# A change to a kernel

A Trainium2 kernel in Tile. Each change is traced through the code before it is run; then its result is given, and at the end why.

## The inputs

From the reference program:

~~~python
kernel_name = 'mk_sandwich_d1_jaxref_r4_72d827'
_drawn_inputs = setup_inputs
def setup_inputs(seed: int=0):
    np.random.seed(seed)
    _w = jnp.asarray
    def _L0_attn_setup():
        import jax, jax.numpy as jnp
        import numpy as np
        D_MODEL = 256
        NUM_HEADS = 16
        D_H = D_MODEL // NUM_HEADS
        BATCH, SEQ = (4, 512)
        key = jax.random.key(seed)
        kx, kq, kk, kv, ko = jax.random.split(key, 5)
        sigma = (2.0 / (D_MODEL + D_MODEL)) ** 0.5
        def trunc(k):
            return jax.random.truncated_normal(k, -3.0, 3.0, (D_MODEL, D_MODEL), dtype=jnp.float32) * sigma
        return {'x': jax.random.normal(kx, (BATCH, SEQ, D_MODEL), dtype=jnp.float32), 'Wq': trunc(kq), 'Wk': trunc(kk), 'Wv': trunc(kv), 'Wo': trunc(ko)}
    _L0_attn_in = _L0_attn_setup()
    def _L0_ffn_setup():
        import jax, jax.numpy as jnp
        import numpy as np
        ALPHA = 1.702
        LIMIT = 7.0
        TOP_K = 2
        key = jax.random.key(seed)
        ks = jax.random.split(key, 4)
        B, S, H, E, I = (2, 256, 256, 8, 512)
        return {'hidden_states': jax.random.normal(ks[0], (B, S, H), jnp.float32), 'router_weight': jax.random.normal(ks[1], (E, H), jnp.float32), 'router_bias': jnp.zeros((E,), jnp.float32), 'gate_up_proj': jax.random.normal(ks[2], (E, H, 2 * I), jnp.float32) * 0.02, 'gate_up_bias': jnp.zeros((E, 2 * I), jnp.float32), 'down_proj': jax.random.normal(ks[3], (E, I, H), jnp.float32) * 0.02, 'down_bias': jnp.zeros((E, H), jnp.float32)}
    _L0_ffn_in = _L0_ffn_setup()
    _d = {'L0_attn_x': _L0_attn_in['x'], 'L0_attn_Wq': _L0_attn_in['Wq'], 'L0_attn_Wk': _L0_attn_in['Wk'], 'L0_attn_Wv': _L0_attn_in['Wv'], 'L0_attn_Wo': _L0_attn_in['Wo'], 'L0_ffn_router_weight': _L0_ffn_in['router_weight'], 'L0_ffn_router_bias': _L0_ffn_in['router_bias'], 'L0_ffn_gate_up_proj': _L0_ffn_in['gate_up_proj'], 'L0_ffn_gate_up_bias': _L0_ffn_in['gate_up_bias'], 'L0_ffn_down_proj': _L0_ffn_in['down_proj'], 'L0_ffn_down_bias': _L0_ffn_in['down_bias']}
    _x0 = _d['L0_attn_x']
    _d['L0_attn_x'] = jax.random.normal(jax.random.fold_in(jax.random.key(seed), 1), (8, 1024, 256), dtype=_x0.dtype)
    del _x0
    return _d
def setup_inputs(seed=0):
    import zlib
    import numpy as np
    out = dict(_drawn_inputs(seed))
    spreads = {'L0_ffn_router_bias': (0.0, 0.486),
     'L0_ffn_gate_up_bias': (0.0, 0.1),
     'L0_ffn_down_bias': (0.0, 0.1)}
    factors = {}
    for name, (base, spread) in spreads.items():
        noise = np.random.default_rng([zlib.crc32(name.encode()), seed]).standard_normal(out[name].shape)
        drawn = base * np.exp(spread * noise) if base else spread * noise
        out[name] = jnp.asarray(drawn.astype(out[name].dtype))
    for name, factor in factors.items():
        out[name] = (out[name] * factor).astype(out[name].dtype)
    return out
~~~

## The kernel

This version passes the check below. Parts that the changes do not touch are left out, as marked.

~~~python
import itertools
from collections import deque
from contextlib import ExitStack
import concourse.bass as bass
import concourse.tile as tile
from concourse import mybir
from concourse.bass import ds, ts
from concourse.masks import make_identity
from concourse._compat import with_exitstack
F32 = mybir.dt.float32
AF = mybir.ActivationFunctionType
ALU = mybir.AluOpType
AX = mybir.AxisListType
PSUM = bass.MemoryType.PSUM
P = 128
EPS = 1e-5
NEG = -3.0e38
ALPHA = 1.702
LIMIT = 7.0
def lockstep(*gens):
    live = list(gens)
    while live:
        for g in list(live):
            if next(g, "end") == "end":
                live.remove(g)
# ... lines 26 to 41 left out
):
    nc = tc.nc
    B, S, D = x.shape
    H = 16
    DH = D // H
    HS = 32
    HG = P // HS
    NG = H // HG
    VS = DH + 1
    KT = D // P
    NB = S // P
    QC = 512
    NC = S // QC
    E = router_w.shape[0]
    FF = down.shape[1]
    FT = FF // P
    TB = 512
    NT = B * S // TB
    NTB = TB // P
    I32 = mybir.dt.int32
    TOPK = 2
    TS = 256
    TN = TS // P
    R = B * S + TS
    ROWS = E * R + TS
    NTILES = (B * S * TOPK - E) // TS + E
    const = ctx.enter_context(tc.tile_pool(name="const", bufs=1))
    small = ctx.enter_context(tc.tile_pool(name="small", bufs=4))
    dram = ctx.enter_context(tc.tile_pool(name="dram", bufs=1, space=bass.MemoryType.DRAM))
    x1_dram = [
        dram.tile([P, NTB, D], F32, tag=f"x1d{t}", name=f"x1d{t}") for t in range(NT)
    ]
    xs_dram = dram.tile([ROWS, D], F32, name="xsd")
    ys_dram = dram.tile([NTILES * TS, D], F32, name="ysd")
    bias_dram = dram.tile([E, P, 2 * FT + D], F32, name="biasd")
    x_t = x.rearrange("b (t n p) d -> (b t) p n d", p=P, n=NTB)
    out_t = out.rearrange("b (t n p) d -> (b t) p n d", p=P, n=NTB)
    ident = const.tile([P, P], F32, name="ident")
    make_identity(nc, ident)
    nhalf = const.tile([P, NTB], F32, name="nhalf")
    nc.gpsimd.memset(nhalf, -0.5)
    cmask = const.tile([P, QC], F32, name="cmask")
# ... lines 84 to 88 left out
    lower = const.tile([P, NTB, E, E], F32, name="lower")
# ... lines 90 to 94 left out
    upper = const.tile([P, NTB, E, E], F32, name="upper")
# ... lines 96 to 100 left out
    before = const.tile([P, P], F32, name="before")
# ... lines 102 to 106 left out
    ones = const.tile([P, P], F32, name="ones")
    nc.gpsimd.memset(ones, 1.0)
    region = const.tile([P, NTB, E], F32, name="region")
# ... lines 110 to 113 left out
    zeros = const.tile([P, TN, D], F32, name="zeros")
    nc.gpsimd.memset(zeros, 0.0)
    wT = {
        name: const.tile([P, KT, D], F32, name=f"w{name}T") for name in ("q", "k", "v", "o")
    }
    rwT = const.tile([P, KT, E], F32, name="rwT")
    rbias = const.tile([P, NTB, E], F32, name="rbias")
    slots = const.tile([P, NT, TOPK, NTB], I32, name="slots")
    is_r = const.tile([P, NT, TOPK, NTB, E], F32, name="is_r")
    chosen_w = const.tile([P, NT, TOPK, NTB], F32, name="chosen_w")
    count = const.tile([P, E], F32, name="count")
    nc.gpsimd.memset(count, 0.0)
    attn = ExitStack()
    xp = attn.enter_context(tc.tile_pool(name="xload", bufs=2))
    def load_x(b):
        xt = xp.tile([P, NB, D], F32, tag="x", name=f"x_{b}")
        for t in range(NB // NTB):
            nc.sync.dma_start(out=xt[:, ts(t, NTB), :], in_=x_t[b * (NB // NTB) + t])
        return xt
    xs = {0: load_x(0)}
    with tc.tile_pool(name="wprep", bufs=2) as wp, tc.tile_pool(
        name="wprep_ps", bufs=2, space=PSUM
    ) as wps:
        for name, w in (("q", wq), ("k", wk), ("v", wv), ("o", wo)):
            wr = wp.tile([P, KT, D], F32, tag="wr")
            nc.sync.dma_start(out=wr, in_=w.rearrange("(t p) i -> p t i", p=P))
            for kt in range(KT):
                ps = wps.tile([P, KT, P], F32, tag="wps")
# ... lines 142 to 148 left out
        rwr = wp.tile([E, D], F32, tag="rwr")
        nc.sync.dma_start(out=rwr, in_=router_w)
        ps = wps.tile([P, KT, E], F32, tag="wps")
        for kt in range(KT):
            nc.tensor.transpose(ps[:, kt, :], rwr[:, ts(kt, P)], ident[:E, :E])
        nc.vector.tensor_copy(rwT, ps)
        gubr = wp.tile([E * 2 * FT, P], F32, tag="gubr")
        nc.sync.dma_start(out=gubr, in_=gate_up_b.rearrange("e (c p) -> (e c) p", p=P))
        ps = wps.tile([P, E * 2 * FT], F32, tag="wps")
        nc.tensor.transpose(ps, gubr, ident[: E * 2 * FT, : E * 2 * FT])
        bias = wp.tile([P, E, 2 * FT + D], F32, tag="bias")
# ... lines 160 to 170 left out
    def ln_stats(src, nb):
        st = small.tile([P, NTB, 6], F32, tag="st", name="st")
        mv = small.tile([P, NTB, 2], F32, tag="mv", name="mv")
        for n in range(nb):
            nc.vector.bn_stats(st[:, n, :], src[:, n, :])
            nc.vector.bn_aggr(mv[:, n, :], st[:, n, :])
        ve = small.tile([P, NTB], F32, tag="ve", name="ve")
        nc.vector.tensor_scalar(
            ve[:, :nb], mv[:, :nb, 1:2].rearrange("p n c -> p (n c)"), EPS, None, ALU.add
        )
        rstd = small.tile([P, NTB], F32, tag="rstd", name="rstd")
        nc.gpsimd.tensor_tensor(rstd[:, :nb], ve[:, :nb], nhalf[:, :nb], ALU.pow)
        return mv, rstd
    def ln_apply(dst, src, mv, rstd, n):
        nc.vector.tensor_scalar(
            dst, src, mv[:, n, 0:1], rstd[:, n : n + 1], ALU.subtract, ALU.mult
        )
    with attn:
        ap1 = attn.enter_context(tc.tile_pool(name="attn1", bufs=1))
        ap2 = attn.enter_context(tc.tile_pool(name="attn2", bufs=2))
        ptp = attn.enter_context(tc.tile_pool(name="pt", bufs=3))
        ps_a = attn.enter_context(tc.tile_pool(name="ps_a", bufs=3, space=PSUM))
        ps_b = attn.enter_context(tc.tile_pool(name="ps_b", bufs=3, space=PSUM))
        ps_v = attn.enter_context(tc.tile_pool(name="ps_v", bufs=1, space=PSUM))
        ps_m = attn.enter_context(tc.tile_pool(name="ps_m", bufs=1, space=PSUM))
        NU = 3
        vps, qPs, kPs = [], [], []
        uns, xnTs = {}, {}
        for i in range(2):
            vp = ap1.tile([P, NB, H * VS + HS - VS], F32, name=f"vpad{i}")
            nc.gpsimd.memset(vp, 1.0)
            vps.append(vp)
        for i in range(NU):
            qPs.append(ap1.tile([P, S], F32, name=f"qP{i}"))
            kp = ap1.tile([P, S], F32, name=f"kP{i}")
            nc.gpsimd.memset(kp, 1.0)
            kPs.append(kp)
        def prep(b):
            xt = xs[b]
            xnT = ap1.tile([P, KT, S], F32, tag="xnT", name=f"xnT_{b}")
            xnTs[b] = xnT
            for t in range(NB // NTB):
                mv, rstd = ln_stats(xt[:, ts(t, NTB), :], NTB)
                yield
                xn = ap2.tile([P, NTB, D], F32, tag="xn", name=f"xn_{b}_{t}")
                for n in range(NTB):
                    ln_apply(xn[:, n, :], xt[:, t * NTB + n, :], mv, rstd, n)
                yield
                for kt in range(KT):
                    ps = ps_m.tile([P, NTB, P], F32, tag="m", name=f"xps_{b}_{t}_{kt}")
                    for n in range(NTB):
                        nc.tensor.transpose(ps[:, n, :], xn[:, n, ts(kt, P)], ident)
                    nc.scalar.copy(xnT[:, kt, ts(t, TB)], ps.rearrange("p n c -> p (n c)"))
                    yield
            for n2 in range(NB // 2):
                ps = ps_m.tile([P, 2, D], F32, tag="m", name=f"vps_{b}_{n2}")
                for k in range(2):
                    for kt in range(KT):
                        nc.tensor.matmul(
                            ps[:, k, :], lhsT=xnT[:, kt, ts(2 * n2 + k, P)], rhs=wT["v"][:, kt, :],
                            start=(kt == 0), stop=(kt == KT - 1),
                        )
                nc.scalar.copy(
                    vps[b % 2][:, ts(n2, 2), : H * VS].rearrange(
                        "p n (h c) -> p n h c", c=VS
                    )[:, :, :, :DH],
                    ps.rearrange("p n (h d) -> p n h d", d=DH),
                )
                yield
        def project(b):
            for g2 in range(NG // 2):
                for name in ("q", "k"):
                    un = ap1.tile([P, S], F32, tag=f"un{name}{g2}", name=f"un{name}_{b}_{g2}")
                    uns[b, g2, name] = un
                    for c in range(NC):
                        ps = ps_m.tile([P, QC], F32, tag="m", name=f"pj{name}_{b}_{g2}_{c}")
                        for kt in range(KT):
                            nc.tensor.matmul(
                                ps, lhsT=wT[name][:, kt, ts(g2, P)], rhs=xnTs[b][:, kt, ts(c, QC)],
                                start=(kt == 0), stop=(kt == KT - 1),
                            )
                        nc.scalar.copy(un[:, ts(c, QC)], ps)
                        yield
        def spread(u):
            b, g = divmod(u, NG)
            for name, dsts in (("q", qPs), ("k", kPs)):
                for hh in range(HG):
                    nc.sync.dma_start(
                        out=dsts[u % NU][ds(hh * HS, DH), :],
                        in_=uns[b, g // 2, name][ds((g % 2 * HG + hh) * DH, DH), :],
                    )
        A_TILES, B_TILES = [], []
# ... lines 263 to 267 left out
        def maxima_tiles(u):
            b, g = divmod(u, NG)
            qP, kP = qPs[u % NU], kPs[u % NU]
            mx = ap2.tile([P, HG, NB, NC], F32, tag="mx", name=f"mx_{u}")
            nc.gpsimd.memset(mx, NEG)
            def rows(c):
                n = QC // P
                nm = ap2.tile([P, HG, n], F32, tag="nm", name=f"nm_{u}_{c}")
                nc.vector.tensor_reduce(nm, mx[:, :, ts(c, n), :], AX.X, ALU.max, negate=True)
                yield
                ps = ps_m.tile([HG * n, P], F32, tag="m", name=f"nmps_{u}_{c}")
                nc.tensor.transpose(ps, nm.rearrange("p h i -> p (h i)"), ident)
                nmT = ap2.tile([HG * n, P], F32, tag="nmT", name=f"nmT_{u}_{c}")
                nc.vector.tensor_copy(nmT, ps)
                for hh in range(HG):
                    nc.sync.dma_start(
                        out=qP[hh * HS + DH : hh * HS + DH + 1, ts(c, QC)].rearrange(
                            "o (i q) -> o i q", q=P
                        ),
                        in_=nmT[ts(hh, n), :],
                    )
                yield
            left = {c: sum(i * P // QC == c for i, _, _ in A_TILES) for c in range(NC)}
            def head(k, hh):
                i, c, w = A_TILES[k]
                r = ds(hh * HS, DH)
                ps = ps_a.tile([P, QC], F32, tag="a", name=f"sa_{u}_{k}_{hh}")
                def scores():
                    nc.tensor.matmul(
                        ps[:, :w], lhsT=qP[r, ts(i, P)], rhs=kP[r, ds(c * QC, w)],
                        start=True, stop=True,
                    )
                def reduce():
                    m = mx[:, hh, i, c : c + 1]
                    if c == i * P // QC:
                        nc.vector.tensor_tensor_reduce(
                            out=ps[:, :w], in0=ps[:, :w], in1=cmask[:, QC - w :],
                            scale=1.0, scalar=NEG, op0=ALU.add, op1=ALU.max, accum_out=m,
                        )
                    else:
                        nc.vector.tensor_reduce(m, ps[:, :w], AX.X, ALU.max)
                return scores, reduce
            def done(k):
                c = A_TILES[k][0] * P // QC
                left[c] -= 1
                if not left[c]:
                    back.appendleft(rows(c))
            return head, done
        def values_tiles(u):
            b, g = divmod(u, NG)
            qP, kP, vp = qPs[u % NU], kPs[u % NU], vps[b % 2]
            state = {}
            def head(k, hh):
                c, j, off = B_TILES[k]
                if k not in state:
                    state[k] = ptp.tile([P, HG, QC], F32, tag="pT", name=f"pT_{u}_{k}")
                pT = state[k]
                r = ds(hh * HS, VS)
                ps = ps_b.tile([P, QC], F32, tag="b", name=f"sb_{u}_{k}_{hh}")
                def scores():
                    nc.tensor.matmul(
                        ps[:, off:], lhsT=kP[r, ts(j, P)], rhs=qP[r, ds(c * QC + off, QC - off)],
                        start=True, stop=True,
                    )
                def exps():
                    nc.scalar.activation(pT[:, hh, off:], ps[:, off:], AF.Exp)
                return scores, exps
            def masked(k):
                c, j, off = B_TILES[k]
                if j * P >= c * QC:
                    d = state[k][:, :, off : off + P]
                    nc.gpsimd.affine_select(
                        out=d, in_=d, compare_op=ALU.is_ge, fill=0.0,
                        base=0, pattern=[[0, HG], [1, P]], channel_multiplier=-1,
                    )
            def weighted(k):
                c, j, off = B_TILES[k]
                last = j == (c + 1) * QC // P - 1
                if j == 0:
                    state["av"] = ps_v.tile([P, QC], F32, tag="v", name=f"av_{u}_{c}")
                av, pT = state["av"], state.pop(k)
                for hh in range(HG):
                    nc.tensor.matmul(
                        av[ds(hh * HS, HS), off:],
                        lhsT=vp[:, j, ds((g * HG + hh) * VS, HS)],
                        rhs=pT[:, hh, off:],
                        start=(j == 0), stop=last,
                    )
                if last:
                    avs = ap2.tile([P, QC], F32, tag="avs", name=f"avs_{u}_{c}")
                    nc.scalar.copy(avs, av)
                    back.appendleft(normalize(u, c, avs))
            return head, masked, weighted
        a_toks = {}
        def normalize(u, c, avs):
            b, g = divmod(u, NG)
            n = QC // P
            if (b, c) not in a_toks:
                a_toks[b, c] = ap2.tile([P, n, H, DH], F32, tag=f"atok{c}", name=f"atok_{b}_{c}")
            a = a_toks[b, c]
            ps = ps_m.tile([P, n, P], F32, tag="m", name=f"avt_{u}_{c}")
            for i in range(n):
                nc.tensor.transpose(ps[:, i, :], avs[:, ts(i, P)], ident)
            ph = ps.rearrange("p i (h r) -> p i h r", r=HS)
            rec = ap2.tile([P, n, HG], F32, tag="rec", name=f"rec_{u}_{c}")
            nc.vector.reciprocal(rec, ph[:, :, :, DH : DH + 1].rearrange("p i h o -> p i (h o)"))
            nc.vector.tensor_tensor(
                a[:, :, ts(g, HG), :], ph[:, :, :, :DH],
                rec.unsqueeze(3).to_broadcast([P, n, HG, DH]), ALU.mult,
            )
            if g == NG - 1:
                back.appendleft(finish(b, c))
            yield
        def finish(b, c):
            a = a_toks.pop((b, c)).rearrange("p n h d -> p n (h d)")
            aT = ap2.tile([P, KT, QC], F32, tag="aT", name=f"aT_{b}_{c}")
            for kt in range(KT):
                ps = ps_m.tile([P, NTB, P], F32, tag="m", name=f"aps_{b}_{c}_{kt}")
                for n in range(NTB):
                    nc.tensor.transpose(ps[:, n, :], a[:, n, ts(kt, P)], ident)
                nc.scalar.copy(aT[:, kt, :], ps.rearrange("p n q -> p (n q)"))
                yield
            y = ap2.tile([P, NTB, D], F32, tag="y", name=f"y_{b}_{c}")
            for n2 in range(NTB // 2):
                ps = ps_m.tile([P, 2, D], F32, tag="m", name=f"yps_{b}_{c}_{n2}")
                for k in range(2):
                    for kt in range(KT):
                        nc.tensor.matmul(
                            ps[:, k, :], lhsT=aT[:, kt, ts(n2 * 2 + k, P)], rhs=wT["o"][:, kt, :],
                            start=(kt == 0), stop=(kt == KT - 1),
                        )
                nc.scalar.copy(y[:, ts(n2, 2), :], ps)
                yield
            mv, rstd = ln_stats(y, NTB)
            yield
            for n in range(NTB):
                ln_apply(y[:, n, :], y[:, n, :], mv, rstd, n)
            nc.gpsimd.tensor_tensor(y, y, xs[b][:, ts(c, NTB), :], ALU.add)
            nc.sync.dma_start(out=x1_dram[b * NC + c], in_=y)
            back.appendleft(route(b * NC + c, y))
            yield
        def route(t, x1):
            mv, rstd = ln_stats(x1, NTB)
            yield
            xn = ap2.tile([P, NTB, D], F32, tag="xn2", name=f"xn2_{t}")
            for n in range(NTB):
                ln_apply(xn[:, n, :], x1[:, n, :], mv, rstd, n)
            yield
            xT = ap1.tile([P, KT, TB], F32, tag="xT", name=f"xT_{t}")
            for kt in range(KT):
                ps = ps_m.tile([P, NTB, P], F32, tag="m", name=f"x2ps_{t}_{kt}")
                for n in range(NTB):
                    nc.tensor.transpose(ps[:, n, :], xn[:, n, ts(kt, P)], ident)
                nc.scalar.copy(xT[:, kt, :], ps.rearrange("p n c -> p (n c)"))
                yield
            lps = ps_m.tile([P, NTB, E], F32, tag="m", name=f"lps_{t}")
            for n in range(NTB):
                for kt in range(KT):
                    nc.tensor.matmul(
                        lps[:, n, :], lhsT=xT[:, kt, ts(n, P)], rhs=rwT[:, kt, :],
                        start=(kt == 0), stop=(kt == KT - 1),
                    )
            lg = ap2.tile([P, NTB, E], F32, tag="lg", name=f"lg_{t}")
            nc.vector.tensor_tensor(lg, lps, rbias, ALU.add)
            mx = small.tile([P, NTB], F32, tag="lmx", name="lmx")
            nc.vector.tensor_reduce(mx, lg, AX.X, ALU.max)
# ... lines 434 to 436 left out
            sc = ap2.tile([P, NTB, E], F32, tag="sc", name=f"sc_{t}")
# ... lines 438 to 440 left out
            yield
            sm = small.tile([P, NTB], F32, tag="lsm", name="lsm")
            nc.vector.tensor_reduce(sm, sc, AX.X, ALU.add)
            nc.vector.reciprocal(sm, sm)
            nc.vector.tensor_tensor(
                sc, sc, sm.unsqueeze(2).to_broadcast([P, NTB, E]), ALU.mult
            )
            rank = ap2.tile([P, NTB, E], F32, tag="rank", name=f"rank_{t}")
            s_j = sc.unsqueeze(2).to_broadcast([P, NTB, E, E])
            s_e = sc.unsqueeze(3).to_broadcast([P, NTB, E, E])
            gt = ap1.tile([P, NTB, E, E], F32, tag="gt", name=f"gt_{t}")
            ge = ap1.tile([P, NTB, E, E], F32, tag="ge", name=f"ge_{t}")
            nc.vector.tensor_tensor(gt, s_j, s_e, ALU.is_gt)
            nc.vector.tensor_tensor(ge, s_j, s_e, ALU.is_ge)
            nc.vector.tensor_tensor(gt, gt, upper, ALU.mult)
            nc.vector.tensor_tensor(ge, ge, lower, ALU.mult)
            nc.vector.tensor_tensor(ge, ge, gt, ALU.add)
            nc.vector.tensor_reduce(rank, ge, AX.X, ALU.add)
            yield
            chosen = ap2.tile([P, NTB, E], F32, tag="chosen", name=f"chosen_{t}")
            for r in range(TOPK):
                nc.vector.tensor_scalar(is_r[:, t, r], rank, float(r), None, ALU.is_equal)
            nc.vector.tensor_scalar(chosen, rank, float(TOPK), None, ALU.is_lt)
            cps = ps_m.tile([P, 2, NTB, E], F32, tag="m", name=f"cps_{t}")
            for k, m in enumerate((before, ones)):
                nc.tensor.matmul(
                    cps[:, k].rearrange("p n e -> p (n e)"), lhsT=m,
                    rhs=chosen.rearrange("p n e -> p (n e)"), start=True, stop=True,
                )
            slot = ap2.tile([P, NTB, E], F32, tag="slot", name=f"slot_{t}")
            nc.vector.tensor_tensor(slot, cps[:, 0], region, ALU.add)
            for n in range(NTB):
                nc.vector.tensor_tensor(slot[:, n, :], slot[:, n, :], count, ALU.add)
                nc.vector.tensor_tensor(count, count, cps[:, 1, n, :], ALU.add)
            yield
            for of, dst in ((slot, slots), (sc, chosen_w)):
                pick = ap2.tile([P, TOPK, NTB, E], F32, tag="pick", name=f"pick_{t}")
# ... lines 478 to 480 left out
                if dst is slots:
                    sf = ap2.tile([P, TOPK, NTB], F32, tag="sf", name=f"sf_{t}")
                    nc.vector.tensor_reduce(sf, pick, AX.X, ALU.add)
                    nc.vector.tensor_copy(slots[:, t], sf)
                else:
                    nc.vector.tensor_reduce(chosen_w[:, t], pick, AX.X, ALU.add)
            for n in range(NTB):
                for r in range(TOPK):
                    nc.gpsimd.indirect_dma_start(
                        out=xs_dram[:, :],
                        out_offset=bass.IndirectOffsetOnAxis(ap=slots[:, t, r, n : n + 1], axis=0),
                        in_=xn[:, n, :], in_offset=None,
                    )
                    yield
        back = deque()
        def pump(n):
            while n and back:
                job = back[0]
                if next(job, "end") == "end":
                    back.remove(job)
                else:
                    n -= 1
        K = len(A_TILES)
        DELAY = 2
        for _ in itertools.chain(prep(0), project(0)):
            pass
        spread(0)
        second, late = None, deque()
        for u in range(B * NG + 1):
            first = None
            if u < B * NG:
                b, g = divmod(u, NG)
                if b + 1 < B:
                    if g == 2:
                        while back:
                            pump(1)
                        xs[b + 1] = load_x(b + 1)
                        back.append(prep(b + 1))
                    if g == 3:
                        while back:
                            pump(1)
                        back.append(project(b + 1))
                if g < NG - 1:
                    spread(u + 1)
                first = maxima_tiles(u)
            for k in range(K):
                for pair in range(2):
                    heads = []
                    for i in range(2):
                        if first:
                            heads.append(first[0](k, 2 * pair + i))
                        if second:
                            heads.append(second[0](k, 2 * (1 - pair) + i))
                    for scores, _ in reversed(heads):
                        scores()
                    for _, use in heads:
                        use()
                    if not pair and (len(late) > DELAY - 1 or (late and not second)):
                        f, kk = late.popleft()
                        f(kk)
                if first:
                    first[1](k)
                if second:
                    second[1](k)
                    late.append((second[2], k))
                pump(2 if back and len(back) > 2 else 1)
            if u < B * NG and g == NG - 1 and b + 1 < B:
                while back:
                    pump(1)
                spread(u + 1)
            second = values_tiles(u) if first else None
        while late:
            f, kk = late.popleft()
            f(kk)
        while back:
            pump(1)
    m1 = ctx.enter_context(tc.tile_pool(name="moe1", bufs=1))
    m2 = ctx.enter_context(tc.tile_pool(name="moe2", bufs=2))
    m3 = ctx.enter_context(tc.tile_pool(name="moe3", bufs=3))
    ps_gu = ctx.enter_context(tc.tile_pool(name="ps_gu", bufs=4, space=PSUM))
    ps_dn = ctx.enter_context(tc.tile_pool(name="ps_dn", bufs=2, space=PSUM))
    ps_x = ctx.enter_context(tc.tile_pool(name="ps_x", bufs=2, space=PSUM))
    cnt = m1.tile([P, E], I32, name="cnt")
    nc.vector.tensor_scalar(cnt, count, float(TS - 1), None, ALU.add)
    nc.vector.tensor_scalar(cnt, cnt, TS.bit_length() - 1, None, ALU.logical_shift_right)
    ntile = m1.tile([P, E], F32, name="ntile")
    nc.vector.tensor_copy(ntile, cnt)
    ends = m1.tile([P, E], F32, name="ends")
# ... lines 569 to 573 left out
    step = m1.tile([P, E], F32, name="step")
    nc.vector.tensor_scalar(step, ntile, float(-TS), float(R), ALU.mult, ALU.add)
    itile = m1.tile([P, NTILES, E], F32, name="itile")
# ... lines 577 to 580 left out
    past = m1.tile([P, NTILES, E], F32, name="past")
# ... lines 582 to 584 left out
    tab = m1.tile([P, 2, NTILES], F32, name="tab")
# ... lines 586 to 595 left out
    itab = m1.tile([P, 2, NTILES], I32, name="itab")
    nc.vector.tensor_copy(itab, tab)
    shift = m1.tile([P, E], F32, name="shift")
# ... lines 599 to 602 left out
    moved = m1.tile([P, nr, E], F32, name="moved")
# ... lines 604 to 607 left out
    places = m1.tile([P, nr], F32, name="places")
# ... lines 609 to 612 left out
    yslots = m1.tile([P, NT, TOPK, NTB], I32, name="yslots")
    nc.vector.tensor_copy(yslots.rearrange("p t r n -> p (t r n)"), places)
    tail = m1.tile([P, E], F32, name="tail")
    nc.vector.tensor_tensor(tail, count, region[:, 0, :], ALU.add)
    itail = m1.tile([P, E], I32, name="itail")
    nc.vector.tensor_copy(itail, tail)
    def loaded(ap, most):
        return nc.values_load(
            ap, engines=[mybir.EngineType.SP], min_val=0, max_val=most,
            skip_runtime_bounds_check_because="tables made on the chip from counts of tokens",
        )
    def rows(dram_tile, at):
        return dram_tile[ds(at, TS), :].rearrange("(n p) d -> p n d", p=P)
    nc.sync.dma_start(out=rows(xs_dram, E * R), in_=zeros)
    for e in range(E):
        at = loaded(itail[0:1, e : e + 1], E * R)
        nc.sync.dma_start(out=rows(xs_dram, at), in_=zeros)
    def load_tile(i):
        e = loaded(itab[0:1, 0, i : i + 1], E - 1)
        at = loaded(itab[0:1, 1, i : i + 1], E * R)
        xs_sb = m3.tile([P, TN, D], F32, tag="xs", name=f"xs_{i}")
        nc.sync.dma_start(out=xs_sb, in_=rows(xs_dram, at))
        wg = m3.tile([P, KT, 2 * FF], F32, tag="wg", name=f"wg_{i}")
# ... lines 636 to 638 left out
        bs = m3.tile([P, 2 * FT + D], F32, tag="bs", name=f"bs_{i}")
# ... lines 640 to 642 left out
        wd = m3.tile([P, FT, D], F32, tag="wd", name=f"wd_{i}")
# ... lines 644 to 647 left out
    def turned(i, xs_sb):
        ps = ps_x.tile([P, KT, TS], F32, tag="x", name=f"xtps_{i}")
        for kt in range(KT):
            for n in range(TN):
                nc.tensor.transpose(ps[:, kt, ts(n, P)], xs_sb[:, n, ts(kt, P)], ident)
        xT = m2.tile([P, KT, TS], F32, tag="xsT", name=f"xsT_{i}")
        nc.scalar.copy(xT, ps)
        return xT
    def hidden(i, xT, wg, bs, act):
        for f in range(FT):
            ps = ps_gu.tile([P, 2, TS], F32, tag="gu", name=f"gu_{i}_{f}")
# ... lines 659 to 666 left out
            gt = m3.tile([P, TS], F32, tag="gate", name=f"gate_{i}_{f}")
# ... lines 668 to 670 left out
            sg = m3.tile([P, TS], F32, tag="sig", name=f"sig_{i}_{f}")
            nc.scalar.activation(sg, gt, AF.Sigmoid, scale=ALPHA)
            up = m3.tile([P, TS], F32, tag="up", name=f"up_{i}_{f}")
# ... lines 674 to 681 left out
    def lower_half(i, act, wd, bs):
        ps = ps_dn.tile([P, TN, D], F32, tag="dn", name=f"dn_{i}")
# ... lines 684 to 690 left out
        y = m2.tile([P, TN, D], F32, tag="ys", name=f"ys_{i}")
# ... lines 692 to 696 left out
    AHEAD = 2
# ... lines 698 to 700 left out
    for i in range(NTILES):
        if i + AHEAD < NTILES:
            loads[i + AHEAD] = load_tile(i + AHEAD)
        _, wg, bs, wd = loads.pop(i)
        act = m2.tile([P, FT, TS], F32, tag="act", name=f"act_{i}")
# ... lines 706 to 713 left out
    def load_both(t):
        x1 = m3.tile([P, NTB, D], F32, tag="x1", name=f"x1_{t}")
        nc.sync.dma_start(out=x1, in_=x1_dram[t])
        yy = m3.tile([P, TOPK, NTB, D], F32, tag="yy", name=f"yy_{t}")
        for n in range(NTB):
            for r in range(TOPK):
                nc.gpsimd.indirect_dma_start(
                    out=yy[:, r, n, :], out_offset=None, in_=ys_dram[:, :],
                    in_offset=bass.IndirectOffsetOnAxis(ap=yslots[:, t, r, n : n + 1], axis=0),
                )
        return x1, yy
    both = {t: load_both(t) for t in range(2)}
    for t in range(NT):
        if t + 2 < NT:
            both[t + 2] = load_both(t + 2)
        x1, yy = both.pop(t)
        acc = m2.tile([P, NTB, D], F32, tag="acc", name=f"acc_{t}")
# ... lines 731 to 738 left out
        mv, rstd = ln_stats(acc, NTB)
        for n in range(NTB):
            ln_apply(acc[:, n, :], acc[:, n, :], mv, rstd, n)
        o = m2.tile([P, NTB, D], F32, tag="o", name=f"o_{t}")
        nc.gpsimd.tensor_tensor(o, acc, x1, ALU.add)
        nc.sync.dma_start(out=out_t[t], in_=o)
_INS = [
# ... lines 746 to 749 left out
_OUTS = [((8, 1024, 256), "float32")]
def kernel(**inputs):
# ... lines 752 to 758 left out
    for name in _INS:
        a = _np.ascontiguousarray(inputs[name])
        arrays[f"in_{name}_dram"] = a
        args.append(
            nc.dram_tensor(
# ... lines 764 to 766 left out
    for i, (shape, dtype) in enumerate(_OUTS):
        dt = _mybir.dt.from_np(_np.dtype(dtype))
        args.append(nc.dram_tensor(f"out_{i}_dram", shape, dt, kind="ExternalOutput").ap())
# ... lines 770 to 775 left out
~~~

## The check

Each version is built for the chip and then run in the instruction-level simulator with its race detector on. The run must end, and the outputs must be finite and agree with the reference within bounds. A version can fail by a data race, a semaphore race, a deadlock, NaN or inf, wrong values, a read of memory that it has not written, or a refusal by the build. The simulator fills memory that was never written with NaN and refuses most reads of bytes that still belong to an earlier tile. Tile gives a tile its slot at its first write; tiles of one tag take their slots in the order in which the code first writes them, while other ready work may be reordered; a deadlock over slots is found when the kernel is built.

## Change 1, to the kernel above

~~~diff
--- before.py
+++ after.py
@@ -168,19 +168,28 @@
         nc.sync.dma_start(out=bias_dram.rearrange("e p c -> p e c"), in_=bias)
         for n in range(NTB):
             nc.sync.dma_start(out=rbias[:, n, :], in_=router_b.partition_broadcast(P))
-    def ln_stats(src, nb):
+    def ln_steps(src, nb):
         st = small.tile([P, NTB, 6], F32, tag="st", name="st")
         mv = small.tile([P, NTB, 2], F32, tag="mv", name="mv")
         for n in range(nb):
             nc.vector.bn_stats(st[:, n, :], src[:, n, :])
             nc.vector.bn_aggr(mv[:, n, :], st[:, n, :])
+            yield 0, 0.6, 0
         ve = small.tile([P, NTB], F32, tag="ve", name="ve")
         nc.vector.tensor_scalar(
             ve[:, :nb], mv[:, :nb, 1:2].rearrange("p n c -> p (n c)"), EPS, None, ALU.add
         )
         rstd = small.tile([P, NTB], F32, tag="rstd", name="rstd")
         nc.gpsimd.tensor_tensor(rstd[:, :nb], ve[:, :nb], nhalf[:, :nb], ALU.pow)
+        yield 0, 0.3, 0
         return mv, rstd
+    def ln_stats(src, nb):
+        steps = ln_steps(src, nb)
+        while True:
+            try:
+                next(steps)
+            except StopIteration as end:
+                return end.value
     def ln_apply(dst, src, mv, rstd, n):
         nc.vector.tensor_scalar(
             dst, src, mv[:, n, 0:1], rstd[:, n : n + 1], ALU.subtract, ALU.mult
@@ -190,9 +199,8 @@
         ap2 = attn.enter_context(tc.tile_pool(name="attn2", bufs=2))
         ptp = attn.enter_context(tc.tile_pool(name="pt", bufs=3))
         ps_a = attn.enter_context(tc.tile_pool(name="ps_a", bufs=3, space=PSUM))
-        ps_b = attn.enter_context(tc.tile_pool(name="ps_b", bufs=3, space=PSUM))
+        ps_b = attn.enter_context(tc.tile_pool(name="ps_b", bufs=4, space=PSUM))
         ps_v = attn.enter_context(tc.tile_pool(name="ps_v", bufs=1, space=PSUM))
-        ps_m = attn.enter_context(tc.tile_pool(name="ps_m", bufs=1, space=PSUM))
         NU = 3
         vps, qPs, kPs = [], [], []
         uns, xnTs = {}, {}
@@ -210,20 +218,19 @@
             xnT = ap1.tile([P, KT, S], F32, tag="xnT", name=f"xnT_{b}")
             xnTs[b] = xnT
             for t in range(NB // NTB):
-                mv, rstd = ln_stats(xt[:, ts(t, NTB), :], NTB)
-                yield
+                mv, rstd = yield from ln_steps(xt[:, ts(t, NTB), :], NTB)
                 xn = ap2.tile([P, NTB, D], F32, tag="xn", name=f"xn_{b}_{t}")
                 for n in range(NTB):
                     ln_apply(xn[:, n, :], xt[:, t * NTB + n, :], mv, rstd, n)
-                yield
+                    yield 0, 0.45, 0
                 for kt in range(KT):
-                    ps = ps_m.tile([P, NTB, P], F32, tag="m", name=f"xps_{b}_{t}_{kt}")
+                    ps = ps_b.tile([P, NTB, P], F32, tag="b", name=f"xps_{b}_{t}_{kt}")
                     for n in range(NTB):
                         nc.tensor.transpose(ps[:, n, :], xn[:, n, ts(kt, P)], ident)
                     nc.scalar.copy(xnT[:, kt, ts(t, TB)], ps.rearrange("p n c -> p (n c)"))
-                    yield
+                    yield 0.5, 0, 0.6
             for n2 in range(NB // 2):
-                ps = ps_m.tile([P, 2, D], F32, tag="m", name=f"vps_{b}_{n2}")
+                ps = ps_b.tile([P, 2, D], F32, tag="b", name=f"vps_{b}_{n2}")
                 for k in range(2):
                     for kt in range(KT):
                         nc.tensor.matmul(
@@ -236,21 +243,21 @@
                     )[:, :, :, :DH],
                     ps.rearrange("p n (h d) -> p n h d", d=DH),
                 )
-                yield
+                yield 1.75, 0, 0.6
         def project(b):
             for g2 in range(NG // 2):
                 for name in ("q", "k"):
                     un = ap1.tile([P, S], F32, tag=f"un{name}{g2}", name=f"un{name}_{b}_{g2}")
                     uns[b, g2, name] = un
                     for c in range(NC):
-                        ps = ps_m.tile([P, QC], F32, tag="m", name=f"pj{name}_{b}_{g2}_{c}")
+                        ps = ps_b.tile([P, QC], F32, tag="b", name=f"pj{name}_{b}_{g2}_{c}")
                         for kt in range(KT):
                             nc.tensor.matmul(
                                 ps, lhsT=wT[name][:, kt, ts(g2, P)], rhs=xnTs[b][:, kt, ts(c, QC)],
                                 start=(kt == 0), stop=(kt == KT - 1),
                             )
                         nc.scalar.copy(un[:, ts(c, QC)], ps)
-                        yield
+                        yield 1.75, 0, 0.6
         def spread(u):
             b, g = divmod(u, NG)
             for name, dsts in (("q", qPs), ("k", kPs)):
@@ -274,8 +281,8 @@
                 n = QC // P
                 nm = ap2.tile([P, HG, n], F32, tag="nm", name=f"nm_{u}_{c}")
                 nc.vector.tensor_reduce(nm, mx[:, :, ts(c, n), :], AX.X, ALU.max, negate=True)
-                yield
-                ps = ps_m.tile([HG * n, P], F32, tag="m", name=f"nmps_{u}_{c}")
+                yield 0, 0.2, 0
+                ps = ps_b.tile([HG * n, P], F32, tag="b", name=f"nmps_{u}_{c}")
                 nc.tensor.transpose(ps, nm.rearrange("p h i -> p (h i)"), ident)
                 nmT = ap2.tile([HG * n, P], F32, tag="nmT", name=f"nmT_{u}_{c}")
                 nc.vector.tensor_copy(nmT, ps)
@@ -286,7 +293,7 @@
                         ),
                         in_=nmT[ts(hh, n), :],
                     )
-                yield
+                yield 0.1, 0.3, 0
             left = {c: sum(i * P // QC == c for i, _, _ in A_TILES) for c in range(NC)}
             def head(k, hh):
                 i, c, w = A_TILES[k]
@@ -365,7 +372,7 @@
             if (b, c) not in a_toks:
                 a_toks[b, c] = ap2.tile([P, n, H, DH], F32, tag=f"atok{c}", name=f"atok_{b}_{c}")
             a = a_toks[b, c]
-            ps = ps_m.tile([P, n, P], F32, tag="m", name=f"avt_{u}_{c}")
+            ps = ps_b.tile([P, n, P], F32, tag="b", name=f"avt_{u}_{c}")
             for i in range(n):
                 nc.tensor.transpose(ps[:, i, :], avs[:, ts(i, P)], ident)
             ph = ps.rearrange("p i (h r) -> p i h r", r=HS)
@@ -377,19 +384,19 @@
             )
             if g == NG - 1:
                 back.appendleft(finish(b, c))
-            yield
+            yield 0.5, 0.65, 0
         def finish(b, c):
             a = a_toks.pop((b, c)).rearrange("p n h d -> p n (h d)")
             aT = ap2.tile([P, KT, QC], F32, tag="aT", name=f"aT_{b}_{c}")
             for kt in range(KT):
-                ps = ps_m.tile([P, NTB, P], F32, tag="m", name=f"aps_{b}_{c}_{kt}")
+                ps = ps_b.tile([P, NTB, P], F32, tag="b", name=f"aps_{b}_{c}_{kt}")
                 for n in range(NTB):
                     nc.tensor.transpose(ps[:, n, :], a[:, n, ts(kt, P)], ident)
                 nc.scalar.copy(aT[:, kt, :], ps.rearrange("p n q -> p (n q)"))
-                yield
+                yield 0.5, 0, 0.6
             y = ap2.tile([P, NTB, D], F32, tag="y", name=f"y_{b}_{c}")
             for n2 in range(NTB // 2):
-                ps = ps_m.tile([P, 2, D], F32, tag="m", name=f"yps_{b}_{c}_{n2}")
+                ps = ps_b.tile([P, 2, D], F32, tag="b", name=f"yps_{b}_{c}_{n2}")
                 for k in range(2):
                     for kt in range(KT):
                         nc.tensor.matmul(
@@ -397,30 +404,29 @@
                             start=(kt == 0), stop=(kt == KT - 1),
                         )
                 nc.scalar.copy(y[:, ts(n2, 2), :], ps)
-                yield
-            mv, rstd = ln_stats(y, NTB)
-            yield
+                yield 1.75, 0, 0.6
+            mv, rstd = yield from ln_steps(y, NTB)
             for n in range(NTB):
                 ln_apply(y[:, n, :], y[:, n, :], mv, rstd, n)
-            nc.gpsimd.tensor_tensor(y, y, xs[b][:, ts(c, NTB), :], ALU.add)
+                nc.gpsimd.tensor_tensor(y[:, n, :], y[:, n, :], xs[b][:, c * NTB + n, :], ALU.add)
+                yield 0, 0.45, 0
             nc.sync.dma_start(out=x1_dram[b * NC + c], in_=y)
             back.appendleft(route(b * NC + c, y))
-            yield
+            yield 0, 0, 0
         def route(t, x1):
-            mv, rstd = ln_stats(x1, NTB)
-            yield
+            mv, rstd = yield from ln_steps(x1, NTB)
             xn = ap2.tile([P, NTB, D], F32, tag="xn2", name=f"xn2_{t}")
             for n in range(NTB):
                 ln_apply(xn[:, n, :], x1[:, n, :], mv, rstd, n)
-            yield
+                yield 0, 0.45, 0
             xT = ap1.tile([P, KT, TB], F32, tag="xT", name=f"xT_{t}")
             for kt in range(KT):
-                ps = ps_m.tile([P, NTB, P], F32, tag="m", name=f"x2ps_{t}_{kt}")
+                ps = ps_b.tile([P, NTB, P], F32, tag="b", name=f"x2ps_{t}_{kt}")
                 for n in range(NTB):
                     nc.tensor.transpose(ps[:, n, :], xn[:, n, ts(kt, P)], ident)
                 nc.scalar.copy(xT[:, kt, :], ps.rearrange("p n c -> p (n c)"))
-                yield
-            lps = ps_m.tile([P, NTB, E], F32, tag="m", name=f"lps_{t}")
+                yield 0.5, 0, 0.6
+            lps = ps_b.tile([P, NTB, E], F32, tag="b", name=f"lps_{t}")
             for n in range(NTB):
                 for kt in range(KT):
                     nc.tensor.matmul(
@@ -429,6 +435,7 @@
                     )
             lg = ap2.tile([P, NTB, E], F32, tag="lg", name=f"lg_{t}")
             nc.vector.tensor_tensor(lg, lps, rbias, ALU.add)
+            yield 0.9, 0.2, 0
             mx = small.tile([P, NTB], F32, tag="lmx", name="lmx")
             nc.vector.tensor_reduce(mx, lg, AX.X, ALU.max)
             nc.vector.tensor_tensor(
@@ -438,13 +445,14 @@
             nc.scalar.activation(
                 sc.rearrange("p n e -> p (n e)"), lg.rearrange("p n e -> p (n e)"), AF.Exp
             )
-            yield
+            yield 0, 0.4, 0.2
             sm = small.tile([P, NTB], F32, tag="lsm", name="lsm")
             nc.vector.tensor_reduce(sm, sc, AX.X, ALU.add)
             nc.vector.reciprocal(sm, sm)
             nc.vector.tensor_tensor(
                 sc, sc, sm.unsqueeze(2).to_broadcast([P, NTB, E]), ALU.mult
             )
+            yield 0, 0.5, 0
             rank = ap2.tile([P, NTB, E], F32, tag="rank", name=f"rank_{t}")
             s_j = sc.unsqueeze(2).to_broadcast([P, NTB, E, E])
             s_e = sc.unsqueeze(3).to_broadcast([P, NTB, E, E])
@@ -452,27 +460,30 @@
             ge = ap1.tile([P, NTB, E, E], F32, tag="ge", name=f"ge_{t}")
             nc.vector.tensor_tensor(gt, s_j, s_e, ALU.is_gt)
             nc.vector.tensor_tensor(ge, s_j, s_e, ALU.is_ge)
+            yield 0, 0.8, 0
             nc.vector.tensor_tensor(gt, gt, upper, ALU.mult)
             nc.vector.tensor_tensor(ge, ge, lower, ALU.mult)
+            yield 0, 0.8, 0
             nc.vector.tensor_tensor(ge, ge, gt, ALU.add)
             nc.vector.tensor_reduce(rank, ge, AX.X, ALU.add)
-            yield
+            yield 0, 0.8, 0
             chosen = ap2.tile([P, NTB, E], F32, tag="chosen", name=f"chosen_{t}")
             for r in range(TOPK):
                 nc.vector.tensor_scalar(is_r[:, t, r], rank, float(r), None, ALU.is_equal)
             nc.vector.tensor_scalar(chosen, rank, float(TOPK), None, ALU.is_lt)
-            cps = ps_m.tile([P, 2, NTB, E], F32, tag="m", name=f"cps_{t}")
+            cps = ps_b.tile([P, 2, NTB, E], F32, tag="b", name=f"cps_{t}")
             for k, m in enumerate((before, ones)):
                 nc.tensor.matmul(
                     cps[:, k].rearrange("p n e -> p (n e)"), lhsT=m,
                     rhs=chosen.rearrange("p n e -> p (n e)"), start=True, stop=True,
                 )
+            yield 0.2, 0.5, 0
             slot = ap2.tile([P, NTB, E], F32, tag="slot", name=f"slot_{t}")
             nc.vector.tensor_tensor(slot, cps[:, 0], region, ALU.add)
             for n in range(NTB):
                 nc.vector.tensor_tensor(slot[:, n, :], slot[:, n, :], count, ALU.add)
                 nc.vector.tensor_tensor(count, count, cps[:, 1, n, :], ALU.add)
-            yield
+                yield 0, 0.4, 0
             for of, dst in ((slot, slots), (sc, chosen_w)):
                 pick = ap2.tile([P, TOPK, NTB, E], F32, tag="pick", name=f"pick_{t}")
                 nc.vector.tensor_tensor(
@@ -484,6 +495,7 @@
                     nc.vector.tensor_copy(slots[:, t], sf)
                 else:
                     nc.vector.tensor_reduce(chosen_w[:, t], pick, AX.X, ALU.add)
+                yield 0, 0.6, 0
             for n in range(NTB):
                 for r in range(TOPK):
                     nc.gpsimd.indirect_dma_start(
@@ -491,69 +503,77 @@
                         out_offset=bass.IndirectOffsetOnAxis(ap=slots[:, t, r, n : n + 1], axis=0),
                         in_=xn[:, n, :], in_offset=None,
                     )
-                    yield
+                    yield 0, 0.1, 0
         back = deque()
-        def pump(n):
-            while n and back:
+        credit = [0.0, 0.0, 0.0]
+        def pump(*us):
+            for i, more in enumerate(us):
+                credit[i] = min(credit[i] + more, 1.0)
+            while back and min(credit) >= 0:
                 job = back[0]
-                if next(job, "end") == "end":
+                cost = next(job, None)
+                if cost is None:
                     back.remove(job)
                 else:
-                    n -= 1
+                    for i, c in enumerate(cost):
+                        credit[i] -= c
+        def finish_all():
+            while back:
+                if next(back[0], None) is None:
+                    back.popleft()
         K = len(A_TILES)
         DELAY = 2
-        for _ in itertools.chain(prep(0), project(0)):
-            pass
-        spread(0)
-        second, late = None, deque()
-        for u in range(B * NG + 1):
-            first = None
-            if u < B * NG:
-                b, g = divmod(u, NG)
-                if b + 1 < B:
-                    if g == 2:
-                        while back:
-                            pump(1)
+        engines = mybir.EngineType
+        with tc.manual_schedule(
+            engines={engines.PE, engines.Activation, engines.DVE, engines.Pool}
+        ):
+            for _ in itertools.chain(prep(0), project(0)):
+                pass
+            spread(0)
+            second, late = None, deque()
+            for u in range(B * NG + 1):
+                first = None
+                if u < B * NG:
+                    b, g = divmod(u, NG)
+                    if b + 1 < B and g == 1:
+                        finish_all()
                         xs[b + 1] = load_x(b + 1)
                         back.append(prep(b + 1))
-                    if g == 3:
-                        while back:
-                            pump(1)
+                    if g < NG - 1:
+                        spread(u + 1)
+                    if b + 1 < B and g == 2:
                         back.append(project(b + 1))
-                if g < NG - 1:
+                    first = maxima_tiles(u)
+                for k in range(K):
+                    for pair in range(2):
+                        heads = []
+                        for i in range(2):
+                            if first:
+                                heads.append(first[0](k, 2 * pair + i))
+                            if second:
+                                heads.append(second[0](k, 2 * (1 - pair) + i))
+                        for scores, _ in reversed(heads):
+                            scores()
+                        for _, use in heads:
+                            use()
+                        if not pair and (len(late) > DELAY - 1 or (late and not second)):
+                            f, kk = late.popleft()
+                            f(kk)
+                        if pair:
+                            if first:
+                                first[1](k)
+                            if second:
+                                second[1](k)
+                                late.append((second[2], k))
+                        pump(0.45, 0.4, 0.6)
+                if u < B * NG and g == NG - 1 and b + 1 < B:
+                    finish_all()
                     spread(u + 1)
-                first = maxima_tiles(u)
-            for k in range(K):
-                for pair in range(2):
-                    heads = []
-                    for i in range(2):
-                        if first:
-                            heads.append(first[0](k, 2 * pair + i))
-                        if second:
-                            heads.append(second[0](k, 2 * (1 - pair) + i))
-                    for scores, _ in reversed(heads):
-                        scores()
-                    for _, use in heads:
-                        use()
-                    if not pair and (len(late) > DELAY - 1 or (late and not second)):
-                        f, kk = late.popleft()
-                        f(kk)
-                if first:
-                    first[1](k)
-                if second:
-                    second[1](k)
-                    late.append((second[2], k))
-                pump(2 if back and len(back) > 2 else 1)
-            if u < B * NG and g == NG - 1 and b + 1 < B:
-                while back:
-                    pump(1)
-                spread(u + 1)
-            second = values_tiles(u) if first else None
-        while late:
-            f, kk = late.popleft()
-            f(kk)
-        while back:
-            pump(1)
+                second = values_tiles(u) if first else None
+            while late:
+                f, kk = late.popleft()
+                f(kk)
+            finish_all()
     m1 = ctx.enter_context(tc.tile_pool(name="moe1", bufs=1))
     m2 = ctx.enter_context(tc.tile_pool(name="moe2", bufs=2))
     m3 = ctx.enter_context(tc.tile_pool(name="moe3", bufs=3))
~~~

### Trace

1. The diff, in order.
   - `ln_stats` becomes the generator `ln_steps` plus a draining wrapper. Tags st, mv, ve, rstd (4 slots each) are unchanged.
   - `ps_b` goes from 3 to 4 slots and `ps_m` goes away. All tag "m" tiles become tag "b".
   - `prep`, `project`, `rows`, `normalize`, `finish` and `route` yield cost triples, with extra yields in the LN, gt/ge, cps and count parts.
   - `finish` adds x per n on Pool.
   - `pump` spends a three-part credit, and `finish_all` drains `back`.
   - The attention loop runs under `tc.manual_schedule` for PE, Activation, DVE and Pool.
   - `load_x(b + 1)` and `prep(b + 1)` move from g == 2 to g == 1, and `project(b + 1)` from g == 3 to g == 2, without a drain before it.

2. PSUM space. It was 3+3+1+1 = 8 banks and is now 3+4+1 = 8. Each converted tile is at most 2 KiB per partition: `[P, 2, D]` F32 is 2048 bytes, `[P, NTB, P]` 2048 bytes. Fits.

3. Is a "b" tile held across a yield? `cps` is written, then read over the yields of the count loop. Score tiles of `values_tiles` come two per pair and each is emptied by its `exps` at once, so three other slots serve them. `lps`, `avt`, `nmps`, `xps`, `pj` and `yps` are read before their yield. No shortage appears here.

4. Does `finish_all` drop a wrong job? `back.popleft()` runs only when `next` returns None. `normalize` and `finish` call `appendleft` and then yield, so the returned value is a tuple in that call. On the next call the new job is `back[0]`. Closed by `yield 0.5, 0.65, 0` and `yield 0, 0, 0`.

5. `ln_stats` wrapper: `return end.value` gives `(mv, rstd)`, and the last phase still calls `mv, rstd = ln_stats(acc, NTB)`. The Pool add `y[:, n, :]` with `xs[b][:, c * NTB + n, :]` covers the same elements as before, all in SBUF, which Pool may read.

6. The moved load. `xp` has `bufs=2`, tag "x". So xs_0 and xs_1 hold the two slots, and xs_2 needs the slot of xs_0, which is free only after every accessor of xs_0. The last accessors are the Pool adds of `finish(0, c)`. Question: are both of those emitted before `load_x(2)`?

7. `load_x(2)` is called at b = 1, g = 1, so u = 5, before the k loop. In iteration u, `second` is `values_tiles(u - 1)`. Thus iteration u = 4 issued the values of unit 3, which is batch 0, g = 3. K: with QC = 512 and causal tiles, four row blocks take one tile and four take two, giving 12. The lists themselves are not printed, but `last = j == (c + 1) * QC // P - 1` implies 4 + 8 = 12 value tiles too.

8. The delay: `late.append((second[2], k))` comes at pair 1, and a pop needs `len(late) > DELAY - 1` at pair 0, so `weighted(k)` is called at k + 2. After u = 4, `late` still holds k = 10 and k = 11 of unit 3. Since `state["av"]` is one tile at a time, the final tile of the list is the last of its chunk: its `weighted` call is what appends `normalize(3, c)`, which appends `finish(0, c)`.

9. `finish_all()` at u = 5 drains `back` only, not `late`. So `load_x(2)` precedes `weighted(11)` of unit 3, called at u = 5, k = 1. In the code before, the call was at g == 2, u = 6; there `late` held k = 10, 11 of unit 4 (batch 1) and the `while back` loop had drained batch 0. The old placement met the two-slot limit; the new one does not.

10. A late accessor alone need not be a cycle if everything that needs xs_2 came after it. Does `prep(2)` start before `finish(0, c)`? `back` is just `[prep(2)]` after `finish_all`. At u = 5, k = 0 the pop is `weighted(10)`, which is not last. `rows` needs its whole chunk, so nothing is put in front of `prep(2)` at k = 0, and two pumps run.

11. Is the credit enough in those two pumps? In u = 4, `normalize(3, 1)` starts at k = 9. Costs then: PE goes down 0.5, 0.5, 0.5, 1.75 against 0.45 a pump, and only six pumps are left in u = 4, so the LN steps are not reached there. A step is taken only at credit ≥ 0. PE credit is thus about 0 on entering u = 5, while DVE and ACT have recovered. Small `rows` charges do not alter this, and `finish_all` charges nothing. Two pumps add 0.9 on PE, so `min(credit) >= 0` is met by k = 0, pair 1. `prep(2)` then emits `nc.vector.bn_stats` on xs_2.

12. The order on DVE. If `manual_schedule` keeps the listed engines in code order, as its name and arguments indicate, this `bn_stats` stands in front of all DVE work of `finish(0, c)`, whose `ln_apply` feeds `nc.gpsimd.tensor_tensor(y[:, n, :], ...xs[b]...)`. The chain: `bn_stats` waits for the DMA into xs_2; the DMA waits for the slot of xs_0; that slot waits for the Pool add; the add waits for `ln_apply`; `ln_apply` is behind `bn_stats` on DVE. The Trainium skill says the VectorE queue is strict FIFO, so nothing overtakes. The cycle closes.

13. The first occurrence: at b = 0, u = 1, xs_1 takes the free second slot, so the failure first comes at b = 1. With B = 8 it is reached by b + 1 < B.

14. Remaining places. gt and ge (one slot each) are now held across yields in `route`; a second `route` entering between them would be a similar cycle. By the costs of step 11 the second chunk interrupts `finish` rather than that part, so it is only a possible fault. `y`, `xn2` and `aT` have two slots, enough for two nested chunks. `count` updates interleaved by n still give distinct slots. The hidden lines of `route` do not bear on this.

15. Weighing. The slot cycle on tag "x" follows from fixed program order and does not depend on timing; the gt/ge concern is weaker and later. The forecast is a deadlock over slots, expected to be found when the kernel is built.

Verdict before the run: it deadlocks (chance of passing: 7 in 100).

### Result

The version deadlocked.

~~~text
DeadlockException: Deadlock detected!
Tile x_2_2439 (needed by I-2440, InstDMACopy from kernel.py::131) is waiting for a slot of tag 'x' of pool 'xload' (bufs=2); all of that tag's slots are held by x_0_123, x_1_538.
Tile sa_5_1_0_2490 (needed by I-2498, InstMatmult from kernel.py::303) is waiting for a slot of tag 'a' of pool 'ps_a' (bufs=3); all of that tag's slots are held by sa_5_0_2_2476, sa_5_0_3_2478, sa_5_1_1_2493.
If the tiles on a line above must be live at the same time, raise bufs= for their tag or give some of them another tag.
  line 790, in kernel: with _tile.TileContext(nc) as tc:
~~~

## Trying a fix

Steps 6 to 12 found it: x_2_2439, needed by the DMA I-2440, is blocked while x_0_123 and x_1_538 hold both slots of 'x'; the waiting sa_5_1_0_2490 is unit 5's stalled score tile. A repair must emit batch 0's delayed chunk before `load_x(2)`.

~~~diff
--- before.py
+++ after.py
@@ -536,6 +536,11 @@
                 if u < B * NG:
                     b, g = divmod(u, NG)
+                    if g == 1:
+                        finish_all()
+                        while late:
+                            f, kk = late.popleft()
+                            f(kk)
+                        finish_all()
                     if b + 1 < B and g == 1:
-                        finish_all()
                         xs[b + 1] = load_x(b + 1)
                         back.append(prep(b + 1))
~~~

Draining `back`, then `late`, then `back` again puts both Pool adds of `finish(0, c)` ahead of `load_x(2)`, so two 'x' slots suffice and no memory is added. Dropping the `b + 1 < B` guard from the drain also covers b = 7, where an unfinished `route(12)` could hold a third live `y` tile. In u = 32 `finish(7, 1)` is likely paused before its LN, leaving two. A miscounted nesting under fixed order remains the main risk. Chance of passing: 84 in 100.

The patched version passed the check.

The pass confirms that issuing the delayed chunk before `load_x(2)` clears the deadlock; it was not run on a chip. The patch cures the fault, but gives up the delay and overlap of that chunk once per batch. "A repair must emit" is too strong: a third "x" slot is another place to mend. "Both Pool adds" is inexact: each chunk now has four adds, and the `finish_all()` of change 1 had already put those of the first chunk ahead of `load_x(2)`; the patch moves the four of the delayed chunk. The first `finish_all()` and the drain at b = 7 are precautions that no run tested alone; the `route(12)` case is an estimate.

## Why change 1 failed

The build's message names the tile that waits and the tiles that hold its slots. The rule behind it: a tile waits until one of its tag's `bufs` slots is released, and that release may not depend on an instruction that stands, on an engine with a fixed order, behind one that waits for the new tile. The kernel before the change loaded at g == 2, after the last delayed `weighted` of the previous batch had been called and `back` had been drained, so two slots were enough.

On a chip. The build stops while the instructions are being ordered, so no program exists and nothing reaches a chip.

The trace in hindsight. Steps 7 to 12 decided it. The tile count of 12 and the tile order rest on unprinted lists; "as its name and arguments indicate" in step 12 was a guess about `manual_schedule`, which the blocked slots in the message bear out. The trace put `bn_stats` at pair 1 at the latest; the held "a" tiles point to pair 0. It closed the cycle on DVE through `ln_apply`; the message also shows PE blocked at a score tile, ahead of the delayed `weighted` call. Step 14 says that the second chunk interrupts `finish`; for batches 0 to 5 that is false, since the `finish_all()` of change 1 at g == 1 empties `back` before the delayed chunk enters. The gt/ge doubt of step 14 did not show: the patched version keeps both `appendleft` calls and passes, and its drains finish older jobs before the delayed chunk enters. For the last batch that rests on an estimate of the credits.

To carry over. When a load is moved earlier in a software pipeline with a fixed issue order, find the last reader of the tile whose slot it reuses, including work still in a delay queue that the drain does not empty. Check that neither this reader nor anything it waits for stands, on any engine, behind an instruction that waits for the new tile.
